# A change to a kernel

A Trainium2 kernel in Tile for eight cores. Each change is traced through the code before it is run; then its result is given, and at the end why.

## The inputs

From the reference program:

~~~python
kernel_name = 'mk_seq_preln_d2_jaxref_r8_9adbea'
~~~

The reference program's inputs, by name, type and shape, before any split over the cores:

~~~text
L0_attn_x: bfloat16 [8, 256, 128]
L0_attn_w_qkv: bfloat16 [384, 128]
L0_attn_w_out: bfloat16 [128, 128]
L0_ffn_w_gate_w: bfloat16 [128, 8]
L0_ffn_w_gate_b: bfloat16 [8]
L0_ffn_W1: bfloat16 [8, 128, 32]
L0_ffn_b1: bfloat16 [8, 32]
L0_ffn_W2: bfloat16 [8, 32, 128]
L0_ffn_b2: bfloat16 [8, 128]
L1_attn_w_kv_down: bfloat16 [128, 128]
L1_attn_w_kv_up: bfloat16 [128, 2048]
L1_attn_w_q: bfloat16 [128, 1024]
L1_attn_w_out: bfloat16 [1024, 128]
L1_ffn_w_in: bfloat16 [512, 128]
L1_ffn_w_out: bfloat16 [128, 256]
L1_ffn_w1: bfloat16 [512, 128]
L1_ffn_w2: bfloat16 [8, 128, 256]
L1_ffn_wg: bfloat16 [2, 128]
L1_ffn_we: bfloat16 [8, 128]
L1_ffn_gb: bfloat16 [2]
L1_ffn_eb: bfloat16 [8]
~~~

## The kernel

This version passes the check below.

~~~python
import ml_dtypes
import numpy as np
import concourse.bass as bass
import concourse.tile as tile
from concourse import bass_isa, mybir
F32 = mybir.dt.float32
BF16 = mybir.dt.bfloat16
I32 = mybir.dt.int32
ALU = mybir.AluOpType
ACT = mybir.ActivationFunctionType
AX = mybir.AxisListType
GROUPS = [list(range(8))]
NEG = -30000.0
def input_shard_spec():
    return {"L0_attn_x": (("core_a", "core_b", "hbm"), None, None)}
def _consts():
    p = np.arange(128)
    ident = np.eye(128)
    keep = (p[:, None] <= p[None, :]).astype(np.float64)
    neg = np.where(p[:, None] <= p[None, :], 0.0, -1e30)
    s = np.arange(256)
    w = np.where(s[:, None] > s[None, :], 1.0, 0.0) + np.where(s[:, None] == s[None, :], -512.0, 0.0)
    w0, w1 = w[0::2], w[1::2]
    bd = np.zeros((128, 16, 9))
    for h in range(16):
        bd[h * 8 : h * 8 + 8, h, :] = 1.0
    jm = np.zeros((128, 4))
    jm[p, (p // 8) % 4] = 1.0
    sel = np.zeros((128, 16))
    sel[p[:48], p[:48] % 16] = 1.0
    negkq = np.where(p[:, None] <= p[None, :], 0.0, NEG)
    parts = [ident, np.eye(128) - 1.0 / 128, jm, bd.reshape(128, 144), keep, neg, w0, w1, negkq, sel]
    names = ["ident", "cen", "jm", "bd", "keep", "neg", "w0", "w1", "negkq", "sel"]
    offs, o = {}, 0
    for n, a in zip(names, parts):
        offs[n] = (o, a.shape[1])
        o += a.shape[1]
    return np.concatenate(parts, 1).astype(ml_dtypes.bfloat16), offs
def bc(ap, axis, n):
    a = ap.unsqueeze(axis)
    shape = list(a.shape)
    shape[axis] = n
    return a.broadcast_to(shape)
def kernel(tc: tile.TileContext, ins: dict, outs: list) -> None:
    nc = tc.nc
    out = outs[0]
    cdata, offs = _consts()
    V, S, P, T = nc.vector, nc.scalar, nc.gpsimd, nc.tensor
    with (
        tc.sbuf_pool(name="cst", bufs=1) as cst,
        tc.sbuf_pool(name="act", bufs=1) as sb,
        tc.sbuf_pool(name="work", bufs=2) as wk,
        tc.psum_pool(name="ps", bufs=5) as psp,
        tc.psum_pool(name="px", bufs=1) as pxp,
        tc.psum_pool(name="pt", bufs=2) as ptp,
    ):
        def ps(shape, name, dtype=F32):
            return psp.tile(shape, dtype, name=name, tag="ps")
        def psx(shape, name, dtype=F32):
            return pxp.tile(shape, dtype, name=name, tag="px")
        def pst(shape, name, dtype=F32):
            return ptp.tile(shape, dtype, name=name, tag="pt")
        def mm(o, l, r, start=True, stop=True):
            return T.matmul(o, l, r, start=start, stop=stop, skip_group_check=True)
        def load(eng, name, shape, src):
            t = cst.tile(shape, BF16, name=name)
            eng.dma_start(out=t[:], in_=src)
            return t
        wz = cst.tile([128, 256], BF16, name="wz")
        V.memset(wz[:], 1.0)
        wps = []
        def warm(n):
            for _ in range(n):
                mm(wps[-1][:, 0:256], wz[:, 0:128], wz[:])
        blk = lambda a: a.rearrange("(i p) d -> p i d", p=128)
        xb = load(nc.sync, "xb", [128, 2, 128], ins["L0_attn_x"][0, :, :].rearrange("(p i) d -> p i d", i=2))
        cc_dram = nc.inline_tensor(cdata, name="kconsts")
        cb = cst.tile([128, cdata.shape[1]], BF16, name="cb")
        c1 = offs["keep"][0]
        nc.scalar.dma_start(out=cb[:, 0:c1], in_=cc_dram[:, 0:c1])
        wqkv = load(nc.sync, "wqkv", [128, 3, 128], blk(ins["L0_attn_w_qkv"][:, :]))
        nc.scalar.dma_start(out=cb[:, c1:], in_=cc_dram[:, c1:])
        wo0 = load(nc.sync, "wo0", [128, 128], ins["L0_attn_w_out"][:, :])
        wdn = load(nc.sync, "wdn", [128, 128], ins["L1_attn_w_kv_down"][:, :])
        wq = load(nc.sync, "wq", [128, 1024], ins["L1_attn_w_q"][:, :])
        wup = load(nc.sync, "wup", [128, 2048], ins["L1_attn_w_kv_up"][:, :])
        wg0 = load(nc.gpsimd, "wg0", [128, 8], ins["L0_ffn_w_gate_w"][:, :])
        gb0 = load(nc.gpsimd, "gb0", [128, 8], ins["L0_ffn_w_gate_b"][:].unsqueeze(0).broadcast_to([128, 8]))
        w1e = load(nc.gpsimd, "w1e", [128, 8, 32], ins["L0_ffn_W1"][:, :, :].rearrange("e d h -> d e h"))
        w2e = load(nc.gpsimd, "w2e", [128, 2, 128], blk(ins["L0_ffn_W2"][:, :, :].flatten_outer_dims()))
        b1b = load(nc.gpsimd, "b1b", [128, 2], ins["L0_ffn_b1"][:, :].flatten().rearrange("(j p) -> p j", p=128))
        b2e = load(nc.gpsimd, "b2e", [8, 128], ins["L0_ffn_b2"][:, :])
        wo1 = load(nc.sync, "wo1", [128, 8, 128], blk(ins["L1_attn_w_out"][:, :]))
        win = cst.tile([128, 8, 128], BF16, name="win")
        nc.sync.dma_start(out=win[:, 0:4], in_=blk(ins["L1_ffn_w_in"][:, :]))
        nc.sync.dma_start(out=win[:, 4:8], in_=blk(ins["L1_ffn_w1"][:, :]))
        wof = load(nc.sync, "wof", [128, 256], ins["L1_ffn_w_out"][:, :])
        w2f = load(nc.sync, "w2f", [128, 8, 256], ins["L1_ffn_w2"][:, :, :].rearrange("e d h -> d e h"))
        wge = cst.tile([10, 128], BF16, name="wge")
        nc.gpsimd.dma_start(out=wge[0:2], in_=ins["L1_ffn_wg"][:, :])
        nc.gpsimd.dma_start(out=wge[2:10], in_=ins["L1_ffn_we"][:, :])
        b10 = cst.tile([128, 10], BF16, name="b10")
        nc.gpsimd.dma_start(out=b10[:, 0:2], in_=ins["L1_ffn_gb"][:].unsqueeze(0).broadcast_to([128, 2]))
        nc.gpsimd.dma_start(out=b10[:, 2:10], in_=ins["L1_ffn_eb"][:].unsqueeze(0).broadcast_to([128, 8]))
        def c(name):
            o, n = offs[name]
            return cb[:, o : o + n]
        ident = c("ident")
        RSQRT, EXP = "abs_reciprocal_sqrt_and_small", "exp_and_others"
        S.preload_act_table_set(RSQRT)
        eps = cst.tile([128, 1], F32, name="eps")
        V.memset(eps[:], 1e-5)
        ENG = {mybir.EngineType.PE, mybir.EngineType.DVE, mybir.EngineType.Activation, mybir.EngineType.Pool}
        ones = cst.tile([128, 1], BF16, name="ones")
        V.memset(ones[:], 1.0)
        ones32 = cst.tile([128, 1], F32, name="ones32")
        V.memset(ones32[:], 1.0)
        ident32 = cst.tile([128, 128], F32, name="ident32")
        jm = cst.tile([128, 4], F32, name="jm")
        def transposes(dst, srcs, eng, nrow=128):
            n = len(srcs)
            pt = pst([128, 8, 128], "ptr", BF16)
            for i, s_ in enumerate(srcs):
                T.transpose(pt[:, i, 0:nrow], s_, ident[0:nrow, 0:nrow])
            if eng is S:
                S.copy(dst, pt[:, 0:n, 0:nrow])
            else:
                eng.tensor_copy(dst, pt[:, 0:n, 0:nrow])
        def ln_tiles(nm):
            return [sb.tile([128, 2, k], F32, name=n + nm) for n, k in (("st", 6), ("mv", 2), ("rs", 1))]
        def ln_stats(xf, tiles):
            st, mv, rs = tiles
            for i in (0, 1):
                V.bn_stats(st[:, i, :], xf[i])
            for i in range(2):
                V.bn_aggr(mv[:, i, :], st[:, i, :])
            S.activation(rs[:], mv[:, :, 1:2], ACT.Abs_reciprocal_sqrt, bias=eps[:])
        def residual(x, xp, tiles):
            st, mv, rs = tiles
            for i in range(2):
                V.bn_stats(st[:, i, :], xp[i][:])
                S.copy(x[:, i, :], xp[i][:])
            for i in range(2):
                V.bn_aggr(mv[:, i, :], st[:, i, :])
            S.activation(rs[:], mv[:, :, 1:2], ACT.Abs_reciprocal_sqrt, bias=eps[:])
        def ln_xn(xf, tiles, between=None):
            st, mv, rs = tiles
            xn = wk.tile([128, 2, 128], BF16, name="xn")
            for i in range(2):
                V.tensor_scalar(xn[:, i, :], xf[:, i, :], mv[:, i, 0:1], rs[:, i], ALU.subtract, ALU.mult)
                if between and i == 0:
                    between()
            return xn
        def ln_T(xn, nm, split=True):
            xnT = sb.tile([128, 256], BF16, name="xnT_" + nm)
            xnTv = xnT[:].rearrange("d (p i) -> d i p", i=2)
            pts = [ps([128, 128], "ptx", BF16) for i in range(2)]
            for i in range(2):
                T.transpose(pts[i][:], xn[:, i, :], ident)
            for i in range(2):
                if split is None or (i == 1 and split):
                    S.copy(xnTv[:, i, :], pts[i][:])
                else:
                    V.tensor_copy(xnTv[:, i, :], pts[i][:])
            return xnT
        def raw_logits(xf, x32, lp, w32, W):
            xp = ps([128, 2, 128], "xTp")
            for i in range(2):
                T.transpose(xp[:, i, :], xf[:, i, :], ident32[:])
            S.copy(x32[:], xp[:])
            warm(W)
            for i in range(2):
                mm(lp[:, i, :], x32[:, i, :], w32, i == 0)
        P.tensor_copy(ident32[:], ident)
        b1f = cst.tile([128, 2], F32, name="b1f")
        va = sb.tile([128, 2, 16, 65], BF16, name="va")
        P.memset(va[:, :, :, 64:65], 1.0)
        v1 = sb.tile([128, 2, 16, 9], BF16, name="v1")
        P.memset(v1[:, :, :, 8:9], 1.0)
        wqkvT = cst.tile([128, 3, 128], BF16, name="wqkvT")
        wdo = cst.tile([128, 2, 128], BF16, name="wdo")
        wdT, wo0T = wdo[:, 0], wdo[:, 1]
        wqT = cst.tile([128, 8, 128], BF16, name="wqT")
        wdkT = cst.tile([128, 8, 128], BF16, name="wdkT")
        am = cst.tile([128, 8, 2, 128], BF16, name="am")
        winT = cst.tile([128, 8, 128], BF16, name="winT")
        wofT = cst.tile([128, 2, 128], BF16, name="wofT")
        w2T = cst.tile([128, 2, 8, 128], BF16, name="w2T")
        wgeT = cst.tile([128, 10], BF16, name="wgeT")
        wgec = cst.tile([128, 11], F32, name="wgec")
        b11 = cst.tile([128, 11], F32, name="b11")
        wp_w2 = []
        x2h = sb.tile([128, 2, 2, 128], BF16, name="x2h")
        def split_hi_lo(h, x):
            P.tensor_copy(h[:, 0], x[:])
            P.tensor_tensor(h[:, 1], x[:], h[:, 0], ALU.subtract)
        latT = cst.tile([128, 256], BF16, name="latT")
        wgc = cst.tile([128, 8], F32, name="wgc")
        with tc.manual_schedule(engines=ENG):
            V.tensor_copy(jm[:], c("jm"))
            wps.append(psx([128, 512], "warm"))
            warm(13)
            wq_pt = pst([128, 3, 128], "ptr3", BF16)
            for i in range(3):
                T.transpose(wq_pt[:, i, :], wqkv[:, i, :], ident)
            warm(3)
            lna = ln_tiles("a0")
            ln_stats([xb[:, 0, :], xb[:, 1, :]], lna)
            S.preload_act_table_set(EXP)
            V.tensor_copy(wqkvT[:], wq_pt[:, 0:3, :])
            xn = ln_xn(xb, lna)
            xnT = ln_T(xn, "a0")
            warm(3)
            qk_ps = ps([128, 2, 256], "qkps")
            for j in (1, 0):
                mm(qk_ps[:, j, :], wqkvT[:, j, :], xnT[:])
            kv_ps = ps([128, 2, 2, 128], "kvps")
            for i in range(2):
                mm(kv_ps[:, i], xnT[:, i * 128 : i * 128 + 128], wqkvT[:, 1:3, :])
            phiT = sb.tile([128, 2, 256], BF16, name="phiT")
            qx = sb.tile([128, 4, 256], BF16, name="qx")
            eqk = sb.tile([128, 2, 256], BF16, name="eqk")
            rq = sb.tile([128, 256], F32, name="rq")
            phik = sb.tile([128, 128], BF16, name="phik")
            ekk = sb.tile([128, 128], BF16, name="ekk")
            S.activation(eqk[:, 1, :], qk_ps[:, 1, :], ACT.Exp)
            S.activation(rq[:], qk_ps[:, 0, :], ACT.Relu, scale=-1.0)
            S.activation(eqk[:, 0, :], rq[:], ACT.Exp, scale=-1.0)
            S.activation(rq[:, 0:128], kv_ps[:, 0, 0, :], ACT.Relu, scale=-1.0)
            S.activation(ekk[:], rq[:, 0:128], ACT.Exp, scale=-1.0)
            V.tensor_scalar(eqk[:, 1, :], eqk[:, 1, :], 1.0, None, ALU.min)
            for j in (1, 0):
                V.scalar_tensor_tensor(phiT[:, j, :], qk_ps[:, j, :], 0.0, eqk[:, j, :], ALU.max, ALU.add)
            pt_wd = pst([128, 2, 128], "ptw", BF16)
            T.transpose(pt_wd[:, 0, :], wdn[:], ident)
            T.transpose(pt_wd[:, 1, :], wo0[:], ident)
            pt_wq = pst([128, 8, 128], "ptq", BF16)
            for j in range(8):
                T.transpose(pt_wq[:, j, :], wq[:, 128 * j : 128 * j + 128], ident)
            for j in range(4):
                if j == 3:
                    S.activation(qx[:, j, :], phiT[:, 0, :], ACT.Copy, scale=jm[:, j : j + 1])
                else:
                    V.tensor_scalar(qx[:, j, :], phiT[:, 0, :], jm[:, j : j + 1], None, ALU.mult)
            V.scalar_tensor_tensor(phik[:], kv_ps[:, 0, 0, :], 0.0, ekk[:], ALU.max, ALU.add)
            S.copy(wdo[:], pt_wd[:])
            S.copy(v1[:, :, :, 0:8], kv_ps[:, :, 1, :].rearrange("p i (h e) -> p i h e", e=8))
            at0 = sb.tile([128, 2, 16, 128], BF16, name="at0")
            keep = c("keep")
            def wdk(j, alloc=pst):
                wp = alloc([128, 4, 128], "wdkps")
                for u in range(4):
                    mm(wp[:, u, :], wup[:, 128 * (4 * j + u) : 128 * (4 * j + u) + 128], wdT)
                return wp
            def score(i, g):
                sp = ps([128, 4, 128], "scps")
                r = slice(32 * g, 32 * g + 32)
                mm(sp[:], phiT[r, 1, i * 128 : i * 128 + 128], qx[r, :, i * 128 : i * 128 + 128])
                return sp
            def masked(i, g, sp, how):
                dst = at0[:, i, 4 * g : 4 * g + 4, :]
                if how == "V":
                    V.tensor_tensor(dst, sp[:], bc(keep, 1, 4), ALU.mult)
                elif how == "M":
                    mm(sp[:], ident, bc(c("neg"), 1, 4), False, True)
                    S.activation(dst, sp[:], ACT.Relu)
                else:
                    S.copy(dst, sp[:])
                    P.affine_select(dst, dst, pattern=[[0, 4], [1, 128]], compare_op=ALU.is_ge, fill=0.0, base=0, channel_multiplier=-1)
            warm(5)
            u01, u00, u03, u02, u11 = score(0, 1), score(0, 0), score(0, 3), score(0, 2), score(1, 1)
            masked(0, 1, u01, "P")
            masked(0, 0, u00, "V")
            masked(0, 3, u03, "P")
            masked(0, 2, u02, "V")
            masked(1, 1, u11, "P")
            u13, u10 = score(1, 3), score(1, 0)
            masked(1, 3, u13, "M")
            u12 = score(1, 2)
            masked(1, 0, u10, "V")
            masked(1, 2, u12, "V")
            P.tensor_copy(b1f[:], b1b[:])
            P.tensor_copy(b11[:, 0:10], b10[:])
            P.tensor_tensor(b11[:, 10:11], b11[:, 1:2], b11[:, 0:1], ALU.subtract)
            s_ps = ps([128, 144], "sps")
            mm(s_ps[:], phik[:], v1[:, 0].rearrange("p h e -> p (h e)"))
            sbd = sb.tile([128, 144], BF16, name="sbd")
            V.tensor_tensor(sbd[:], s_ps[:], c("bd"), ALU.mult)
            oT = sb.tile([128, 256], BF16, name="oT")
            den = sb.tile([128, 2, 16], F32, name="den")
            o0 = sb.tile([128, 2, 16, 8], BF16, name="o0")
            def numer(i):
                nps = ps([128, 16, 9], "nps")
                for k, g in enumerate((0, 1, 2, 3) if i == 0 else (1, 3, 0, 2)):
                    for h in range(4 * g, 4 * g + 4):
                        mm(nps[:, h, :], at0[:, i, h, :], v1[:, i, h, :], k == 0 and h == 4 * g, i == 0)
                if i == 1:
                    mm(nps[:].rearrange("p h e -> p (h e)"), phiT[:, 0, 128:256], sbd[:], False, True)
                return nps
            def norm(i, nps):
                V.tensor_scalar(den[:, i], nps[:, :, 8], 1e-6, None, ALU.max)
                V.reciprocal(den[:, i], den[:, i])
                V.tensor_tensor(o0[:, i], nps[:, :, 0:8], bc(den[:, i], 2, 8), ALU.mult)
                pt = ps([128, 128], "pto", BF16)
                T.transpose(pt[:], o0[:, i].rearrange("p h e -> p (h e)"), ident)
                return pt
            def amul(par, j):
                wp = pst([128, 4, 128], "amps")
                b = 64 * par
                for u in range(4):
                    mm(wp[:, u, :], wqT[b : b + 64, 4 * j + u, :], wdkT[b : b + 64, 4 * j + u, :])
                return am[:, 4 * j : 4 * j + 4, par, :], wp[:]
            def am_copy(prod, lo=0, hi=4, eng=S):
                dst, wp = prod
                if eng is S:
                    S.activation(dst[:, lo:hi], wp[:, lo:hi], ACT.Copy, scale=0.125)
                else:
                    V.tensor_scalar(dst[:, lo:hi], wp[:, lo:hi], 0.125, None, ALU.mult)
            n0 = numer(0)
            wpk = [wdk(0)]
            S.copy(wdkT[:, 0:4, :], wpk[0][:])
            n1 = numer(1)
            gp = ps([128, 8], "gp")
            mm(gp[:], c("cen"), wg0[:])
            S.copy(wqT[:], pt_wq[:])
            S.copy(wgc[:], gp[:])
            S.preload_act_table_set(RSQRT)
            warm(2)
            wpk.append(wdk(1, ps))
            pt0 = norm(0, n0)
            pt1 = norm(1, n1)
            V.tensor_copy(oT[:, 0:128], pt0[:])
            V.tensor_copy(wdkT[:, 4:6, :], wpk[1][:, 0:2])
            V.tensor_copy(oT[:, 128:256], pt1[:])
            V.tensor_copy(wdkT[:, 6:8, :], wpk[1][:, 2:4])
            x1p = [ps([128, 128], "op0") for i in range(2)]
            for i in range(2):
                mm(x1p[i][:], ident, xb[:, i, :], True, False)
            for i in range(2):
                mm(x1p[i][:], oT[:, i::2], wo0T, False, True)
            x1 = sb.tile([128, 2, 128], F32, name="x1")
            lnb = ln_tiles("f0")
            residual(x1, x1p, lnb)
            S.preload_act_table_set("gelu_and_others")
            x32 = sb.tile([128, 2, 128], F32, name="x32_f0")
            warm(4)
            xTp = ps([128, 2, 128], "xTp")
            for i in range(2):
                T.transpose(xTp[:, i, :], x1[:, i, :], ident32[:])
            am00 = amul(0, 0)
            am10 = amul(1, 0)
            x1h = sb.tile([128, 2, 2, 128], BF16, name="x1h")
            split_hi_lo(x1h, x1)
            xn = ln_xn(x1, lnb, lambda: V.tensor_copy(x32[:], xTp[:]))
            am_copy(am00, 0, 2, V)
            warm(1)
            lp = ps([128, 2, 8], "lgp")
            for i in range(2):
                mm(lp[:, i, :], x32[:, i, :], wgc[:], i == 0)
            xnT = ln_T(xn, "f0", None)
            vv = ps([128, 2, 256], "vv")
            v8 = ps([8, 256], "v8")
            x2p = [ps([128, 128], "f0ps") for i in range(2)]
            def expert_ident():
                for i in range(2):
                    for k in range(2):
                        mm(x2p[i][:], ident, x1h[:, k, i, :], k == 0, False)
            expert_ident()
            h_ps = ps([128, 2, 256], "hps")
            for j in range(2):
                mm(h_ps[:, j, :], w1e[:, 4 * j : 4 * j + 4, :].rearrange("p e h -> p (e h)"), xnT[:])
            am_copy(am00, 2, 4)
            rs = lnb[2]
            lg = sb.tile([128, 2, 8], F32, name="lg")
            top = sb.tile([128, 2, 8], F32, name="top")
            un = sb.tile([128, 2, 8], BF16, name="un")
            for i in range(2):
                V.scalar_tensor_tensor(lg[:, i, :], lp[:, i, :], rs[:, i], gb0[:], ALU.mult, ALU.add)
            for i in range(2):
                V.max(top[:, i, :], lg[:, i, :])
            unx = sb.tile([128, 2, 8, 32], BF16, name="unx")
            for i in (1, 0):
                V.tensor_scalar(un[:, i, :], lg[:, i, :], top[:, i, 1:2], None, ALU.is_lt)
                (P if i else V).tensor_copy(unx[:, i], bc(un[:, i], 2, 32))
            lga = sb.tile([128, 9, 16], F32, name="lga")
            with tc.collective(replica_groups=GROUPS, shared_outs=[lga[:, 0:8, :]], sems=1) as cc:
                (recv,) = cc.sems
                inc = cc.remote_dma_broadcast_einops(lga[:, 0:8, :], lg[:].rearrange("p a b -> p (a b)"), remote_sem=recv, repeat="R p f -> S p R f")
                cc.wait_inc(recv, inc, acquire=[lga[:, 0:8, :]])
            hg = sb.tile([128, 2, 256], BF16, name="hg")
            hm = sb.tile([128, 2, 256], BF16, name="hm")
            sel8 = sb.tile([8, 256], BF16, name="sel8")
            flag = sb.tile([1, 1], F32, name="flag")
            few = sb.tile([1, 8], F32, name="few")
            x2 = sb.tile([128, 2, 128], F32, name="x2")
            lnc = ln_tiles("a1")
            cnt_ps = wps[-1][0:1, 256:264]
            def selection():
                for j in range(2):
                    for i in range(2):
                        mm(vv[:, j, :], unx[:, i, 4 * j : 4 * j + 4, :].rearrange("p e h -> p (e h)"), c("w%d" % i), j == 0 and i == 0, i == 1)
            def expert_selected():
                for i in range(2):
                    mm(v8[:], un[:, i, :], c("w%d" % i), i == 0, i == 1)
                V.tensor_scalar(sel8[:], v8[:], -384.0, None, ALU.is_ge)
            def expert_mask():
                for j in range(2):
                    V.scalar_tensor_tensor(hm[:, j, :], vv[:, j, :], -384.0, hg[:, j, :], ALU.is_ge, ALU.mult)
            def expert_out():
                for i in range(2):
                    mm(x2p[i][:], sel8[:, i::2], b2e[:], False, False)
                for i in range(2):
                    mm(x2p[i][:], hm[:, 0, i::2], w2e[:, 0, :], False, False)
                for i in range(2):
                    mm(x2p[i][:], hm[:, 1, i::2], w2e[:, 1, :], False, True)
            for j in range(2):
                S.activation(hg[:, j, :], h_ps[:, j, :], ACT.Gelu, bias=b1f[:, j : j + 1])
            S.preload_act_table_set(RSQRT)
            for i in range(2):
                mm(cnt_ps, ones[:], un[:, i, :], i == 0, i == 1)
            V.tensor_scalar(few[:], cnt_ps, 128.0, None, ALU.is_lt, ALU.add, accum_out=flag[:])
            expert_selected()
            selection()
            am01 = amul(0, 1)
            am_copy(am10)
            expert_mask()
            rv = nc.values_load(flag[0:1, 0:1].bitcast(I32), min_val=0, max_val=2**31 - 1)
            expert_out()
            with tc.If(rv > 0):
                S.preload_act_table_set(EXP)
                V.tensor_copy(lga[:, 8, :], lg[:].rearrange("p i e -> p (i e)"))
                la = lga[:].rearrange("p r (i e) -> p (r i) e", e=8)
                tpa = sb.tile([128, 18, 8], F32, name="tpa")
                gz = sb.tile([128, 18, 8], F32, name="gz")
                gs = sb.tile([128, 18], F32, name="gs")
                gm = sb.tile([128, 18, 8], F32, name="gm")
                for k in range(18):
                    V.max(tpa[:, k, :], la[:, k, :])
                V.tensor_tensor(gz[:], la, tpa[:, :, 0:1].broadcast_to([128, 18, 8]), ALU.subtract)
                S.activation(gz[:], gz[:], ACT.Exp)
                V.tensor_tensor(gm[:], la, tpa[:, :, 1:2].broadcast_to([128, 18, 8]), ALU.is_ge)
                V.tensor_reduce(gs[:], gz[:], AX.X, ALU.add)
                V.reciprocal(gs[:], gs[:])
                V.tensor_tensor(gm[:], gm[:], gz[:], ALU.mult)
                V.tensor_tensor(gm[:], gm[:], bc(gs[:], 2, 8), ALU.mult)
                dsum = sb.tile([128, 16], F32, name="dsum")
                V.tensor_reduce(dsum[:], gm[:, 0:16, :].rearrange("p (r i) e -> p (i e) r", i=2), AX.X, ALU.add)
                V.tensor_scalar(dsum[:], dsum[:], 1e-6, None, ALU.add)
                V.reciprocal(dsum[:], dsum[:])
                route = sb.tile([128, 16], F32, name="route")
                V.scalar_tensor_tensor(route[:], gm[:, 16:18, :].rearrange("p i e -> p (i e)"), 8.0, dsum[:], ALU.mult, ALU.mult)
                parts = sb.tile([128, 3, 16], BF16, name="parts")
                rest = sb.tile([128, 2, 16], F32, name="rest")
                V.tensor_copy(parts[:, 0, :], route[:])
                V.tensor_tensor(rest[:, 0, :], route[:], parts[:, 0, :], ALU.subtract)
                V.tensor_copy(parts[:, 1, :], rest[:, 0, :])
                V.tensor_tensor(rest[:, 1, :], rest[:, 0, :], parts[:, 1, :], ALU.subtract)
                V.tensor_copy(parts[:, 2, :], rest[:, 1, :])
                rt_ps = h_ps[0:48, 0, 0:64].bitcast(BF16)
                T.transpose(rt_ps, parts[:].rearrange("p k c -> p (k c)"), ident)
                rT = sb.tile([48, 128], BF16, name="rT")
                V.tensor_copy(rT[:], rt_ps)
                junk = [[sb.tile([128, 256], BF16, name="junk%d%d" % (k, i)) for i in range(2)] for k in range(2)]
                rank = [sb.tile([128, 2, 4], F32, name="rank%d" % k) for k in range(2)]
                for k in range(4):
                    rb = (h_ps, vv)[k % 2]
                    es_ = (2 * (k // 2) + 4 * (k % 2), 2 * (k // 2) + 4 * (k % 2) + 1)
                    for q, e_ in enumerate(es_):
                        for i in range(2):
                            hot = c("sel")[0:48, 8 * i + e_ : 8 * i + e_ + 1].broadcast_to([48, 128])
                            mm(rb[:, q, 128 * i : 128 * i + 128], hot, rT[:], q == 0 and i == 0, True)
                    for q, e_ in enumerate(es_):
                        for i in range(2):
                            r1 = route[:, 8 * i + e_ : 8 * i + e_ + 1]
                            acc = rank[k % 2][:, i, e_ % 4 : e_ % 4 + 1]
                            if k % 2 == 0:
                                V.tensor_scalar(junk[0][i][:], rb[:, q, :], r1, None, ALU.is_gt, ALU.add, accum_out=acc)
                            else:
                                S.activation(junk[1][i][:], rb[:, q, :], ACT.Sign, bias=r1, scale=-1.0, accum_out=acc)
                V.scalar_tensor_tensor(un[:, :, 0:4], rank[0][:], 127.5, un[:, :, 0:4], ALU.is_gt, ALU.max)
                V.scalar_tensor_tensor(un[:, :, 4:8], rank[1][:], -0.5, un[:, :, 4:8], ALU.is_lt, ALU.max)
                V.tensor_copy(unx[:], bc(un[:], 3, 32))
                expert_ident()
                selection()
                expert_selected()
                expert_mask()
                expert_out()
                S.preload_act_table_set(RSQRT)
            am11 = amul(1, 1)
            residual(x2, x2p, lnc)
            am_copy(am11, 0, 2, V)
            warm(2)
            S.preload_act_table_set(EXP)
            am_copy(am01)
            warm(4)
            xn = ln_xn(x2, lnc)
            xnT = ln_T(xn, "a1", False)
            am_copy(am11, 2, 4, V)
            warm(3)
            split_hi_lo(x2h, x2)
        def w2_T(j, eng):
            transposes(w2T[:, j], [w2f[:, e_, 128 * j : 128 * j + 128] for e_ in range(8)], eng)
        gT = sb.tile([128, 16, 256], BF16, name="gT")
        e0 = sb.tile([128, 16, 256], BF16, name="e0")
        e1 = sb.tile([128, 16, 128], BF16, name="e1")
        gmm = []
        def gproj(h2, eng):
            gp_ = ps([128, 2, 256], "gps")
            for u in range(2):
                last = mm(gp_[:, u, :], am[:, h2, u, :], xnT[:])
            gmm.append(last.ins)
            if eng is S:
                S.copy(gT[:, 2 * h2 : 2 * h2 + 2, :], gp_[:])
            else:
                V.tensor_copy(gT[:, 2 * h2 : 2 * h2 + 2, :], gp_[:])
        def causal(a):
            P.affine_select(a, a, pattern=[[0, a.shape[1]], [1, 128]], compare_op=ALU.is_ge, fill=0.0, base=0, channel_multiplier=-1)
        def sc0(h2):
            p0 = ps([128, 2, 256], "t0")
            mm(p0[:], xnT[:, 0:128], gT[:, 2 * h2 : 2 * h2 + 2, :])
            S.activation(e0[:, 2 * h2 : 2 * h2 + 2, :], p0[:], ACT.Exp)
            causal(e0[:, 2 * h2 : 2 * h2 + 2, 0:128])
        exps = []
        def sc1(h4):
            p1 = psx([128, 4, 128], "t1")
            mm(p1[:], xnT[:, 128:256], gT[:, 4 * h4 : 4 * h4 + 4, 128:256])
            exps.append(S.activation(e1[:, 4 * h4 : 4 * h4 + 4, :], p1[:], ACT.Exp).ins)
            causal(e1[:, 4 * h4 : 4 * h4 + 4, :])
        def vproj(i, u):
            pv = ps([128, 8, 64], "pv")
            mm(pv[:].rearrange("p h d -> p (h d)"), latT[:, 128 * i : 128 * i + 128], wup[:, 1024 + 512 * u : 1536 + 512 * u])
            S.copy(va[:, i, 8 * u : 8 * u + 8, 0:64], pv[:])
        yb = sb.tile([128, 2, 16, 64], BF16, name="yb")
        yT = sb.tile([128, 8, 256], BF16, name="yT")
        rden = sb.tile([128, 2, 16], F32, name="rden")
        def pv_(i, h4, alloc=ps, between=None):
            yp = alloc([128, 4, 65], "yp")
            for u in range(4):
                h = 4 * h4 + u
                mm(yp[:, u, :], e0[:, h, 128 * i : 128 * i + 128], va[:, 0, h, :], u == 0, i == 0)
                if i == 1:
                    mm(yp[:, u, :], e1[:, h, :], va[:, 1, h, :], False, True)
            V.reciprocal(rden[:, i, 4 * h4 : 4 * h4 + 4], yp[:, :, 64])
            if between:
                between()
            V.tensor_tensor(yb[:, i, 4 * h4 : 4 * h4 + 4, :], yp[:, :, 0:64], bc(rden[:, i, 4 * h4 : 4 * h4 + 4], 2, 64), ALU.mult)
        def ytrans(i, w, eng):
            pt = pst([128, 4, 128], "pty", BF16)
            for j in range(4):
                T.transpose(pt[:, j, :], yb[:, i, 8 * w + 2 * j : 8 * w + 2 * j + 2, :].rearrange("p h d -> p (h d)"), ident)
            dst = yT[:, 4 * w : 4 * w + 4, 128 * i : 128 * i + 128]
            if eng is None:
                last_pt.append(pt)
            elif eng is S:
                S.copy(dst, pt[:])
            else:
                V.tensor_copy(dst, pt[:])
        x3p = [None, None]
        last_pt = []
        def ident_x2():
            for i in range(2):
                for k in range(2):
                    mm(x3p[i][:], ident, x2h[:, k, i, :], k == 0, False)
        def outproj1():
            for j in range(4):
                for i in range(2):
                    mm(x3p[i][:], yT[:, j, i::2], wo1[:, j, :], False, False)
        with tc.manual_schedule(engines=ENG):
            gp_ = [ps([128, 256], "gps") for u in range(2)]
            for u in range(2):
                mm(gp_[u][:], am[:, 0, u, :], xnT[:])
            V.tensor_copy(gT[:, 0, :], gp_[0][:])
            S.copy(gT[:, 1, :], gp_[1][:])
            lat = pst([128, 256], "lat")
            mm(lat[:], wdn[:], xnT[:])
            S.copy(latT[:], lat[:])
            gproj(1, V)
            sc0(0)
            vproj(0, 0)
            gproj(2, V)
            sc0(1)
            sc1(0)
            pt_wge = pst([128, 10], "ptwge", BF16)
            T.transpose(pt_wge[:], wge[:], ident[0:10, 0:10])
            V.tensor_copy(wgeT[:], pt_wge[:])
            gproj(3, V)
            vproj(1, 0)
            gp = pst([128, 10], "gp1")
            mm(gp[:], c("cen"), wgeT[:])
            V.tensor_copy(wgec[:, 0:10], gp[:])
            V.tensor_tensor(wgec[:, 10:11], wgec[:, 1:2], wgec[:, 0:1], ALU.subtract)
            sc0(2)
            pv_(0, 0, ps, lambda: gproj(4, V))
            sc0(3)
            pv_(1, 0, ps, lambda: gproj(5, V))
            sc1(1)
            vproj(0, 1)
            sc0(4)
            pv_(0, 1, ps, lambda: gproj(6, V))
            sc0(5)
            pv_(1, 1, ps, lambda: gproj(7, V))
            sc1(2)
            vproj(1, 1)
            sc0(6)
            pv_(0, 2, ps, lambda: ytrans(0, 0, V))
            sc0(7)
            sc1(3)
            pv_(1, 2)
            ytrans(1, 0, S)
            S.preload_act_table_set(RSQRT)
            x3p[0] = ps([128, 128], "op1")
            x3p[1] = ps([128, 128], "op1")
            ident_x2()
            pv_(0, 3)
            w2_T(0, V)
            wps.append(psx([128, 256], "warm2"))
            okd = sb.tile([128, 2, 16], F32, name="okd")
            oks = sb.tile([128, 1], F32, name="oks")
            flag2 = sb.tile([1, 1], I32, name="flag2")
            okf = okd[:].rearrange("p i h -> p (i h)")
            rdf = rden[:].rearrange("p i h -> p (i h)")
            V.tensor_scalar(okf[:, 0:28], rdf[:, 0:28], 1e20, None, ALU.is_lt)
            pv_(1, 3, ps, lambda: V.tensor_scalar(okf[:, 28:32], rdf[:, 28:32], 1e20, None, ALU.is_lt))
            V.scalar_tensor_tensor(okd[:], rden[:], 1e-30, okd[:], ALU.is_gt, ALU.mult, accum_out=oks[:])
            ytrans(0, 1, S)
            outproj1()
            pt_w2 = ps([128, 8, 128], "ptw2", BF16)
            for e_ in range(8):
                T.transpose(pt_w2[:, e_, :], w2f[:, e_, 128:256], ident)
            ok_ps = psx([1, 1], "okps")
            ytrans(1, 1, None)
            mm(ok_ps[:], oks[:], ones32[:])
            pt_win = pst([128, 8, 128], "ptwin", BF16)
            for j in range(8):
                T.transpose(pt_win[:, j, :], win[:, j, :], ident)
            S.copy(winT[:], pt_win[:])
            V.tensor_copy(yT[:, 4:8, 128:256], last_pt[0][:])
            V.tensor_scalar(flag2[:], ok_ps[:], 4095.5, None, ALU.is_lt)
            V.tensor_copy(w2T[:, 1], pt_w2[:])
        wps.append(psx([128, 256], "warm3"))
        x3 = sb.tile([128, 2, 128], F32, name="x3")
        x32f = sb.tile([128, 2, 128], F32, name="x32_f1")
        lp = ps([128, 2, 11], "lgp")
        lnf = ln_tiles("f1")
        def outproj2():
            for i in range(2):
                for j in range(4, 8):
                    mm(x3p[i][:], yT[:, j, i::2], wo1[:, j, :], False, j == 7)
        with tc.manual_schedule(engines=ENG):
            outproj2()
            rv2 = nc.values_load(flag2[0:1, 0:1], min_val=0, max_val=1)
            with tc.If(rv2 > 0):
                S.preload_act_table_set(EXP)
                s0 = sb.tile([128, 16, 256], F32, name="s0")
                s1 = sb.tile([128, 16, 128], F32, name="s1")
                m0 = sb.tile([128, 16, 256], F32, name="m0")
                m1 = sb.tile([128, 16, 128], F32, name="m1")
                for h2 in range(8):
                    p0 = ps([128, 2, 256], "r0")
                    mm(p0[:], xnT[:, 0:128], gT[:, 2 * h2 : 2 * h2 + 2, :], True, False)
                    mm(p0[:, :, 0:128], ident, bc(c("negkq"), 1, 2), False, True)
                    S.copy(s0[:, 2 * h2 : 2 * h2 + 2, :], p0[:])
                for h4 in range(4):
                    p1 = ps([128, 4, 128], "r1")
                    mm(p1[:], xnT[:, 128:256], gT[:, 4 * h4 : 4 * h4 + 4, 128:256], True, False)
                    mm(p1[:], ident, bc(c("negkq"), 1, 4), False, True)
                    V.tensor_copy(s1[:, 4 * h4 : 4 * h4 + 4, :], p1[:])
                flat = lambda t: t[:].rearrange("p a b -> p (a b)")
                P.partition_all_reduce(flat(m0), flat(s0), 128, bass_isa.ReduceOp.max)
                P.partition_all_reduce(flat(m1), flat(s1), 128, bass_isa.ReduceOp.max)
                V.tensor_tensor(m0[:, :, 128:256], m0[:, :, 128:256], m1[:], ALU.max)
                V.tensor_tensor(s0[:], s0[:], m0[:], ALU.subtract)
                V.tensor_tensor(s1[:], s1[:], m0[:, :, 128:256], ALU.subtract)
                S.activation(e0[:], s0[:], ACT.Exp)
                S.activation(e1[:], s1[:], ACT.Exp)
                for i in range(2):
                    for h4 in range(4):
                        pv_(i, h4, ps)
                    for w in range(2):
                        ytrans(i, w, V)
                ident_x2()
                outproj1()
                outproj2()
                S.preload_act_table_set(RSQRT)
            warm(3)
            residual(x3, x3p, lnf)
            xTp = ps([128, 2, 128], "xTp")
            for i in range(2):
                T.transpose(xTp[:, i, :], x3[:, i, :], ident32[:])
            warm(4)
            S.copy(x32f[:], xTp[:])
            S.preload_act_table_set("silu_and_others")
            xn = ln_xn(x3, lnf)
            xnT = ln_T(xn, "f1", False)
            for i in range(2):
                mm(lp[:, i, :], x32f[:, i, :], wgec[:], i == 0)
            rs = lnf[2]
            rl = sb.tile([128, 2, 11], F32, name="rl")
            for i in range(2):
                V.scalar_tensor_tensor(rl[:, i, :], lp[:, i, :], rs[:, i], b11[:], ALU.mult, ALU.add)
            dg = rl[:, :, 10:11]
            off = sb.tile([128, 2, 2], F32, name="off")
            V.tensor_scalar(off[:, :, 0:1], dg, 0.0, NEG, ALU.is_gt, ALU.mult)
            V.tensor_scalar(off[:, :, 1:2], dg, 0.0, NEG, ALU.is_le, ALU.mult)
            z9 = sb.tile([128, 2, 9], F32, name="z9")
            V.scalar_tensor_tensor(z9[:, :, 8], dg[:, :, 0], -1.0, dg[:, :, 0], ALU.mult, ALU.min)
            le = sb.tile([128, 2, 2, 4], F32, name="le")
            V.tensor_tensor(le[:], rl[:, :, 2:10].rearrange("p i (g k) -> p i g k", g=2), bc(off[:], 3, 4), ALU.add)
            lv = le[:].rearrange("p i g k -> p i (g k)")
            tp = sb.tile([128, 2, 8], F32, name="tp")
            for i in range(2):
                V.max(tp[:, i, :], lv[:, i, :])
            hh = sb.tile([128, 2, 2, 256], BF16, name="hh")
            ha, hb, sa = [None, None], [None, None], [None, None]
            for w in (1, 0):
                ha[w] = ps([128, 2, 256], "ha")
                hb[w] = ps([128, 2, 256], "hb")
                sa[w] = sb.tile([128, 2, 256], BF16, name="sa%d" % w)
                for u in range(2):
                    mm(ha[w][:, u, :], winT[:, 4 * w + u, :], xnT[:])
                for u in range(2):
                    mm(hb[w][:, u, :], winT[:, 4 * w + 2 + u, :], xnT[:])
            S.activation(sa[1][:], ha[1][:], ACT.Silu)
            V.tensor_tensor(hh[:, 1, 0], hb[1][:, 0], sa[1][:, 0], ALU.mult)
            V.tensor_tensor(z9[:, :, 0:8], lv, tp[:, :, 0:1].broadcast_to([128, 2, 8]), ALU.subtract)
            wse = sb.tile([128, 2, 8], F32, name="wse")
            V.tensor_tensor(wse[:], lv, tp[:, :, 1:2].broadcast_to([128, 2, 8]), ALU.is_ge)
            V.tensor_tensor(hh[:, 1, 1], hb[1][:, 1], sa[1][:, 1], ALU.mult)
            th = sb.tile([128, 2, 9], F32, name="th")
            S.activation(th[:], z9[:], ACT.Tanh, scale=-0.5)
            S.activation(sa[0][:], ha[0][:], ACT.Silu)
            dn = sb.tile([128, 2, 9], F32, name="dn")
            V.tensor_scalar(dn[:], th[:], 1.0, None, ALU.add)
            V.reciprocal(dn[:], dn[:])
            es = sb.tile([128, 2], F32, name="es")
            V.tensor_reduce(es[:], dn[:, :, 0:8], AX.X, ALU.add)
            V.scalar_tensor_tensor(wse[:], dn[:, :, 0:8], -0.5, wse[:], ALU.add, ALU.mult)
            transposes(wofT[:], [wof[:, 128 * j : 128 * j + 128] for j in range(2)], S)
            prod = sb.tile([128, 2, 8, 128], BF16, name="prod")
            yps = {}
            for i in range(2):
                for u in range(2):
                    yps[i, u] = ps([128, 4, 128], "yps")
                for j in range(2):
                    for u in range(2):
                        mm(yps[i, u][:], hh[:, 1, j, i::2], w2T[:, j, 4 * u : 4 * u + 4, :], j == 0, j == 1)
            fs = pst([128, 2, 128], "fsps")
            fp = [psx([128, 128], "f1ps"), pst([128, 128], "f1ps")]
            def prods(i):
                V.tensor_tensor(prod[:, i, 0:4, :], yps[i, 0][:], bc(wse[:, i, 0:4], 2, 128), ALU.mult)
                for e_ in range(4):
                    S.activation(prod[:, i, 4 + e_, :], yps[i, 1][:, e_, :], ACT.Copy, scale=wse[:, i, 4 + e_ : 5 + e_])
            prods(0)
            V.scalar_tensor_tensor(es[:], es[:], -4.0, dn[:, :, 8], ALU.add, ALU.mult)
            V.tensor_tensor(hh[:, 0], hb[0][:], sa[0][:], ALU.mult)
            V.reciprocal(es[:], es[:])
            prods(1)
            for e_ in range(4):
                mm(fp[0][:], ident, prod[:, 0, e_, :], e_ == 0, False)
            for i in range(2):
                for j in range(2):
                    mm(fs[:, i, :], hh[:, 0, j, i::2], wofT[:, j, :], i == 0 and j == 0, j == 1)
            V.tensor_tensor(x3[:], x3[:], fs[:], ALU.add)
            V.tensor_scalar(es[:], es[:], 0.5, None, ALU.mult)
            for e_ in range(4, 8):
                mm(fp[0][:], ident, prod[:, 0, e_, :], False, e_ == 7)
            for e_ in range(8):
                mm(fp[1][:], ident, prod[:, 1, e_, :], e_ == 0, e_ == 7)
            xo = sb.tile([128, 2, 128], BF16, name="xo")
            for i in range(2):
                V.scalar_tensor_tensor(xo[:, i, :], fp[i][:], es[:, i : i + 1], x3[:, i, :], ALU.mult, ALU.add)
        NP = 4
        W = 128 // NP
        every = [sb.tile([128, 8, 256], BF16, name="every%d" % k) for k in range(NP)]
        part = [every[k][W * k : W * k + W] for k in range(NP)]
        xf = xo[:].rearrange("p a b -> p (a b)")
        with tc.collective(replica_groups=GROUPS, shared_outs=part, sems=NP) as cc:
            incs = [
                cc.remote_dma_broadcast_einops(part[k], xf[W * k : W * k + W], remote_sem=cc.sems[k], repeat="R p f -> S p R f")
                for k in range(NP)
            ]
            for k in range(NP):
                cc.wait_inc(cc.sems[k], incs[k], acquire=[part[k]])
        ov = out[:, :, :].rearrange("b (p i) d -> p b (i d)", i=2)
        for k in range(NP):
            (nc.scalar if k % 2 else nc.sync).dma_start(out=ov[W * k : W * k + W], in_=part[k])
~~~

## The check

Each version is built for the chip and then run in the instruction-level simulator with its race detector on. The run must end, and the outputs must be finite and agree with the reference within bounds. A version can fail by a data race, a semaphore race, a deadlock, NaN or inf, wrong values, a read of memory that it has not written, or a refusal by the build. The simulator fills memory that was never written with NaN and refuses most reads of bytes that still belong to an earlier tile. Tile gives a tile its slot at its first write; tiles of one tag take their slots in the order in which the code first writes them, while other ready work may be reordered; a deadlock over slots is found when the kernel is built.

## Change 1, to the kernel above

~~~diff
--- before.py
+++ after.py
@@ -424,10 +424,13 @@
             am01 = amul(0, 1)
             am_copy(am10)
             expert_mask()
+            expert_out()
+            am11 = amul(1, 1)
+            residual(x2, x2p, lnc)
+            S.preload_act_table_set(EXP)
+            warm(2)
             rv = nc.values_load(flag[0:1, 0:1].bitcast(I32), min_val=0, max_val=2**31 - 1)
-            expert_out()
             with tc.If(rv > 0):
-                S.preload_act_table_set(EXP)
                 V.tensor_copy(lga[:, 8, :], lg[:].rearrange("p i e -> p (i e)"))
                 la = lga[:].rearrange("p r (i e) -> p (r i) e", e=8)
                 tpa = sb.tile([128, 18, 8], F32, name="tpa")
@@ -486,11 +489,9 @@
                 expert_mask()
                 expert_out()
                 S.preload_act_table_set(RSQRT)
-            am11 = amul(1, 1)
-            residual(x2, x2p, lnc)
+                residual(x2, x2p, lnc)
+                S.preload_act_table_set(EXP)
             am_copy(am11, 0, 2, V)
-            warm(2)
-            S.preload_act_table_set(EXP)
             am_copy(am01)
             warm(4)
             xn = ln_xn(x2, lnc)
@@ -498,8 +499,8 @@
             am_copy(am11, 2, 4, V)
             warm(3)
             split_hi_lo(x2h, x2)
-        def w2_T(j, eng):
-            transposes(w2T[:, j], [w2f[:, e_, 128 * j : 128 * j + 128] for e_ in range(8)], eng)
+        def w2_T(j, eng, lo, hi):
+            transposes(w2T[:, j, lo:hi], [w2f[:, e_, 128 * j : 128 * j + 128] for e_ in range(lo, hi)], eng)
         gT = sb.tile([128, 16, 256], BF16, name="gT")
         e0 = sb.tile([128, 16, 256], BF16, name="e0")
         e1 = sb.tile([128, 16, 128], BF16, name="e1")
@@ -515,17 +516,23 @@
                 V.tensor_copy(gT[:, 2 * h2 : 2 * h2 + 2, :], gp_[:])
         def causal(a):
             P.affine_select(a, a, pattern=[[0, a.shape[1]], [1, 128]], compare_op=ALU.is_ge, fill=0.0, base=0, channel_multiplier=-1)
-        def sc0(h2):
+        def sc0(h2, masked=False):
             p0 = ps([128, 2, 256], "t0")
-            mm(p0[:], xnT[:, 0:128], gT[:, 2 * h2 : 2 * h2 + 2, :])
+            mm(p0[:], xnT[:, 0:128], gT[:, 2 * h2 : 2 * h2 + 2, :], True, not masked)
+            if masked:
+                mm(p0[:, :, 0:128], ident, bc(c("neg"), 1, 2), False, True)
             S.activation(e0[:, 2 * h2 : 2 * h2 + 2, :], p0[:], ACT.Exp)
-            causal(e0[:, 2 * h2 : 2 * h2 + 2, 0:128])
+            if not masked:
+                causal(e0[:, 2 * h2 : 2 * h2 + 2, 0:128])
         exps = []
-        def sc1(h4):
+        def sc1(h4, masked=False):
             p1 = psx([128, 4, 128], "t1")
-            mm(p1[:], xnT[:, 128:256], gT[:, 4 * h4 : 4 * h4 + 4, 128:256])
+            mm(p1[:], xnT[:, 128:256], gT[:, 4 * h4 : 4 * h4 + 4, 128:256], True, not masked)
+            if masked:
+                mm(p1[:], ident, bc(c("neg"), 1, 4), False, True)
             exps.append(S.activation(e1[:, 4 * h4 : 4 * h4 + 4, :], p1[:], ACT.Exp).ins)
-            causal(e1[:, 4 * h4 : 4 * h4 + 4, :])
+            if not masked:
+                causal(e1[:, 4 * h4 : 4 * h4 + 4, :])
         def vproj(i, u):
             pv = ps([128, 8, 64], "pv")
             mm(pv[:].rearrange("p h d -> p (h d)"), latT[:, 128 * i : 128 * i + 128], wup[:, 1024 + 512 * u : 1536 + 512 * u])
@@ -592,27 +599,27 @@
             sc0(2)
             pv_(0, 0, ps, lambda: gproj(4, V))
             sc0(3)
+            sc1(1)
             pv_(1, 0, ps, lambda: gproj(5, V))
-            sc1(1)
             vproj(0, 1)
             sc0(4)
+            w2_T(0, S, 0, 4)
             pv_(0, 1, ps, lambda: gproj(6, V))
             sc0(5)
+            sc1(2)
             pv_(1, 1, ps, lambda: gproj(7, V))
-            sc1(2)
             vproj(1, 1)
             sc0(6)
+            w2_T(0, S, 4, 8)
             pv_(0, 2, ps, lambda: ytrans(0, 0, V))
-            sc0(7)
-            sc1(3)
+            sc0(7, True)
+            sc1(3, True)
             pv_(1, 2)
             ytrans(1, 0, S)
-            S.preload_act_table_set(RSQRT)
             x3p[0] = ps([128, 128], "op1")
             x3p[1] = ps([128, 128], "op1")
             ident_x2()
             pv_(0, 3)
-            w2_T(0, V)
             wps.append(psx([128, 256], "warm2"))
             okd = sb.tile([128, 2, 16], F32, name="okd")
             oks = sb.tile([128, 1], F32, name="oks")
@@ -620,20 +627,17 @@
             okf = okd[:].rearrange("p i h -> p (i h)")
             rdf = rden[:].rearrange("p i h -> p (i h)")
             V.tensor_scalar(okf[:, 0:28], rdf[:, 0:28], 1e20, None, ALU.is_lt)
+            ytrans(0, 1, S)
+            S.preload_act_table_set(RSQRT)
+            outproj1()
             pv_(1, 3, ps, lambda: V.tensor_scalar(okf[:, 28:32], rdf[:, 28:32], 1e20, None, ALU.is_lt))
             V.scalar_tensor_tensor(okd[:], rden[:], 1e-30, okd[:], ALU.is_gt, ALU.mult, accum_out=oks[:])
-            ytrans(0, 1, S)
-            outproj1()
             pt_w2 = ps([128, 8, 128], "ptw2", BF16)
             for e_ in range(8):
                 T.transpose(pt_w2[:, e_, :], w2f[:, e_, 128:256], ident)
             ok_ps = psx([1, 1], "okps")
             ytrans(1, 1, None)
             mm(ok_ps[:], oks[:], ones32[:])
-            pt_win = pst([128, 8, 128], "ptwin", BF16)
-            for j in range(8):
-                T.transpose(pt_win[:, j, :], win[:, j, :], ident)
-            S.copy(winT[:], pt_win[:])
             V.tensor_copy(yT[:, 4:8, 128:256], last_pt[0][:])
             V.tensor_scalar(flag2[:], ok_ps[:], 4095.5, None, ALU.is_lt)
             V.tensor_copy(w2T[:, 1], pt_w2[:])
@@ -648,6 +652,10 @@
                     mm(x3p[i][:], yT[:, j, i::2], wo1[:, j, :], False, j == 7)
         with tc.manual_schedule(engines=ENG):
             outproj2()
+            pt_win = pst([128, 8, 128], "ptwin", BF16)
+            for j in range(8):
+                T.transpose(pt_win[:, j, :], win[:, j, :], ident)
+            residual(x3, x3p, lnf)
             rv2 = nc.values_load(flag2[0:1, 0:1], min_val=0, max_val=1)
             with tc.If(rv2 > 0):
                 S.preload_act_table_set(EXP)
@@ -682,8 +690,9 @@
                 outproj1()
                 outproj2()
                 S.preload_act_table_set(RSQRT)
+                residual(x3, x3p, lnf)
+            S.copy(winT[:], pt_win[:])
             warm(3)
-            residual(x3, x3p, lnf)
             xTp = ps([128, 2, 128], "xTp")
             for i in range(2):
                 T.transpose(xTp[:, i, :], x3[:, i, :], ident32[:])
~~~

### Trace

1. The diff in order.
   - Routing block: `expert_out()`, `amul(1, 1)`, `residual(x2, x2p, lnc)`, an EXP preload and `warm(2)` move ahead of `values_load(flag...)`. The EXP preload at the head of the If goes; a second `residual` plus EXP preload joins its end. Touches x2p, x2, lnc, tag "pt", bank "px".
   - `w2_T` gains lo/hi.
   - `sc0`/`sc1` gain `masked`, adding a matmul with `neg`.
   - Attention order: `sc1(1)` and `sc1(2)` earlier, `w2_T(0)` in two halves through S, heads 12..15 masked on PE.
   - `ytrans(0, 1, S)` and `outproj1()` move before `pv_(1, 3)`, with the RSQRT preload now between them.
   - `pt_win` is written after `outproj2()`, with its copy to winT after the second If. `residual(x3...)` runs before that If and again inside it.

2. First block, "ps" slots. Live: vv, v8, x2p[0], x2p[1], h_ps, which is all five. Does the earlier residual need a sixth? `residual` only runs bn_stats, copies, bn_aggr and one activation, so it allocates nothing. x2p stays held until the If's residual; vv, v8 and h_ps are also used in the If. The next "ps" request is `ln_T`, after the If, when all five can be released. No cycle.

3. "pt" slots, two. am00 takes one, am10 the other. am00 is fully copied by `am_copy(am00, 2, 4)`, so am01 takes its slot. am11 needs am10's slot, and `am_copy(am10)` precedes `amul(1, 1)` in the code. S reaches that copy after the Gelus and a preload, neither depending on am11. Through the If am01 and am11 hold both slots; does the If allocate "pt"? Its matmuls write h_ps, vv, v8 and x2p, and `rt_ps` is a view of h_ps. None is requested.

4. Values of x2p. `expert_ident()` opened each bank with k == 0 as start; `expert_out()` adds sel8 and both hm halves, then the first residual reads. If the branch is taken, `expert_ident()` starts each bank again, so the Trainium skill's first_mm rule overwrites the old sum, and `expert_out()` rebuilds it from new un, sel8 and hm. The second residual rewrites x2, mv and rs. The first residual's V and S reads against the branch's PE writes are tile accesses that Tile orders. If the branch is skipped, x2 and rs already hold the result. Both paths are complete.

5. Activation tables. RSQRT is preloaded after the Gelus; in between S runs only the Copy for am10. The first residual's Abs_reciprocal_sqrt therefore has its set. EXP follows; the branch enters with EXP, uses Exp and Sign as before, loads RSQRT, runs residual, loads EXP. Both paths leave EXP. `warm(2)` writes columns 0:256 of the bank whose 256:264 is cnt_ps; the read by `few` comes first and is tracked, and the count is not read again.

6. The masked scores. `sc0(7, True)`: the first matmul covers 2x256 = 512 columns with start, setting bits. The second writes `p0[:, :, 0:128]`, 2x128 columns, without start, so it adds there. rhs `bc(c("neg"), 1, 2)` is [128, 2, 128], matching. neg is 0 for p <= j and -1e30 otherwise, the same condition as affine_select's -p + j >= 0. Could identity times -1e30 give inf or NaN? Zero times -1e30 is a zero, and the sum is finite in fp32; Exp of about -1e30 is 0, the former fill. Columns 128:256 never see stop; the PSUM page says last_mm has no observable effect, and `mm` passes skip_group_check. `sc1(3, True)` masks all 4x128 columns, as the diagonal block requires.

7. Order of producers in attention. `sc1(1)` reads heads 4..7: gproj(2) and gproj(3) are earlier. `sc1(2)` reads heads 8..11: gproj(4) sits in pv_(0,0), gproj(5) in pv_(1,0), both earlier than the new place. `sc1(3)` needs gproj(6) and gproj(7), in pv_(0,1) and pv_(1,1). pv_(1,1) reads e1 heads 4..7, written. The single "px" slot passes from t1 to t1 after each Exp, which S issues before the next request; no wait runs backward.

8. `w2_T`: lo..hi gives four transposes into pt[:, 0:4] and a copy to w2T[:, 0, 0:4], then 4:8. Shapes are [128, 4, 128] on both sides; all eight experts are written. These "pt" tiles follow gp1, already copied, and are drained by S.copy at once.

9. `ytrans(0, 1, S)` reads yb[:, 0, 8:16], made by pv_(0,2) and pv_(0,3). `outproj1()` reads yT 0..3, from ytrans(0,0) and ytrans(1,0). RSQRT now follows that S copy; the last Exps, sc0(7) and sc1(3), precede it.

10. pt_win stays live across the second If, where `ytrans(i, w, V)` asks for "pt" four times. Two slots, one held: does the second ytrans require pt_win's slot, released only after the If? Under strict rotation it would. Slots come from a free pool, however, and the unchanged code already needs that: x3p[0] and x3p[1] hold two of five "ps" slots while the branch writes eight r0, four r1 and eight yp tiles. Each pty is copied by V before the next needs room, so the second slot recycles. last_pt was copied out by `V.tensor_copy(yT[:, 4:8, 128:256]...)` earlier. No deadlock.

11. Second residual pair. x3p after `outproj2()` is complete; RSQRT is active. The taken branch restarts x3p through `ident_x2()`, rebuilds it, reloads RSQRT and recomputes x3 and lnf. winT is copied before ha reads it, and pt_win was fully written by eight transposes. `lp` and xTp find "ps" room once the branch's tiles and x3p release.

12. Weighing: SBUF does not grow and every moved read has its writer ahead. The riskiest access is pt_win held across the If with ytrans on the same tag; the free pool and the prompt V copies close it. Next is the speculative x2p sum, closed by the restart in `expert_ident()`. The forecast is a pass.

Verdict before the run: it passes the check (chance of passing: 84 in 100).

### Result

The version deadlocked.

~~~text
concourse.bass_interp.DeadlockException: Deadlock detected!
Tile pty_1063 (needed by I-974, BassTileConditionalBlock from kernel.py::660) is waiting for a slot of tag 'pt' of pool 'pt' (bufs=2); only 1 of that tag's slots is held (by ptwin_944), but this control-flow block can't start until as many are free as its body uses.
If the tiles on a line above must be live at the same time, raise bufs= for their tag or give some of them another tag.
Core 0, ins I-1159, InstTensorCopy from kernel.py::694 deadlocked waiting for instruction I-974, BassTileConditionalBlock from kernel.py::660 to start in instruction I-1159
Core 0, ins I-1160, InstMatmult from kernel.py::64 deadlocked waiting for instruction I-974, BassTileConditionalBlock from kernel.py::660 to start in instruction I-1160
Core 0, ins I-1161, InstMatmult from kernel.py::64 deadlocked waiting for instruction I-1160, InstMatmult from kernel.py::64 to start in instruction I-1161
Core 0, ins I-1162, InstMatmult from kernel.py::64 deadlocked waiting for instruction I-1161, InstMatmult from kernel.py::64 to start in instruction I-1162
Core 0, ins I-1164, InstMatmult from kernel.py::698 deadlocked waiting for instruction I-1153, InstTensorCopy from kernel.py::142 to complete in instruction I-1164
Core 0, ins I-1164, InstMatmult from kernel.py::698 deadlocked waiting for instruction I-1109, InstMatmult from kernel.py::64 to start in instruction I-1164
Core 0, ins I-1164, InstMatmult from kernel.py::698 deadlocked waiting for instruction I-1162, InstMatmult from kernel.py::64 to start in instruction I-1164
Core 0, ins I-1165, InstMatmult from kernel.py::698 deadlocked waiting for instruction I-1155, InstTensorCopy from kernel.py::142 to complete in instruction I-1165
Core 0, ins I-1165, InstMatmult from kernel.py::698 deadlocked waiting for instruction I-1164, InstMatmult from kernel.py::698 to start in instruction I-1165
Core 0, ins I-1165, InstMatmult from kernel.py::698 deadlocked waiting for instruction I-1109, I
~~~

## Trying a fix

The message says that `pty_1063`, needed by the conditional block I-974, waits for a slot of tag 'pt' (bufs=2) while `ptwin_944` holds one, and that the block cannot start until as many slots are free as its body uses. The body of `tc.If(rv2 > 0)` calls `ytrans(i, w, V)` four times, and these tiles use both slots. `pt_win` is written before the If, but its only reader, `S.copy(winT[:], pt_win[:])`, was moved behind it. The block waits for that slot; the copy waits for the block. Recycling one slot inside the body, as step 10 argued, is not enough. A repair can end `pt_win` before the block. Moving the copy in front of `rv2` does so, keeps the transposes after `outproj2()`, and needs no further PSUM. The message is cut.

~~~diff
--- before.py
+++ after.py
@@ -657,4 +657,5 @@
                 T.transpose(pt_win[:, j, :], win[:, j, :], ident)
             residual(x3, x3p, lnf)
+            S.copy(winT[:], pt_win[:])
             rv2 = nc.values_load(flag2[0:1, 0:1], min_val=0, max_val=1)
             with tc.If(rv2 > 0):
@@ -692,5 +693,4 @@
                 S.preload_act_table_set(RSQRT)
                 residual(x3, x3p, lnf)
-            S.copy(winT[:], pt_win[:])
             warm(3)
             xTp = ps([128, 2, 128], "xTp")
~~~

With the copy ahead of the If, both 'pt' slots are free at its start: `last_pt` was copied to yT earlier and `pt_win` has no later reader. The copy waits only for the eight transposes. In tag "ps" the block meets the two x3p tiles, as before the change. The first If asks for no 'pt' tile, so am01 and am11 do not block it. The remaining risk is a fault in the moved residuals or masks that the deadlock hid; it looks small. Chance of passing: 88 in 100.

The patched version passed the check.

The pass confirms that the block can start once the copy to winT precedes it, and it shows no second fault; the patched version was not run on a chip. The patch cures the fault for the check and gives up only the copy's deferral past the If. The forecast's "The copy waits only for the eight transposes" is too narrow: in the manual schedule it also stands behind `residual(x3, x3p, lnf)` on the scalar engine.

## Why change 1 failed

The rule that decides the case is in the message: a control-flow block "can't start until as many are free as its body uses". That the body's use counts as two slots of tag "pt" is inferred from the refusal with one slot held, and the pass with none held agrees. Before the change, `S.copy(winT[:], pt_win[:])` stood directly after the transposes, ahead of the If, and freed the slot.

On a chip. The build stops while the instructions are being ordered, so no program exists and nothing reaches a chip.

The trace in hindsight. Step 10 reached the right place and closed it wrongly: "Each pty is copied by V before the next needs room, so the second slot recycles." It assumed that the block starts with one free slot and draws tiles as it goes.

Its support does not hold either. In the unchanged code x3p holds two "ps" slots, which shows only that a body may recycle among the three left; it does not show that one of two suffices for `pty`. The printed code showed a "pt" tile written before the block, read only after it, and the same tag used inside with `bufs=2`. Step 3 had made that very check for the first If, where no "pt" tile is requested.

Step 12 repeated the error by naming this access as closed by "the free pool and the prompt V copies". Step 1's "heads 12..15 masked on PE" is too wide as well, without bearing on the result: `sc0(6)` is called without `masked`, so the `e0` scores of heads 12 and 13 are still masked by `P.affine_select`. The patched version leaves the other moves of the change in place and passes.

To carry over. When a change makes a tile that the body does not use live across a Tile If, with its write before and its last read after, check whether the body uses that tag, and count the slots that such tiles leave to the block at its start against the slots that the body uses, not against one tile at a time.
